# A change to a kernel

A Trainium2 kernel in raw Bass. Each change is traced through the code before it is run; then its result is given, and at the end why.

## The inputs

From the reference program:

~~~python
kernel_name = 'mk_flamingo_gated_d1_seqx_r4_e39b7e'
~~~

The reference program's inputs, by name, type and shape:

~~~text
x: float32 [8, 512, 256]
ctx_1024: float32 [8, 1601, 256]
g_xattn: float32 [1]
g_ffn: float32 [1]
L0_xattn_Wq: float32 [256, 256]
L0_xattn_Wk: float32 [256, 256]
L0_xattn_Wv: float32 [256, 256]
L0_xattn_Wo: float32 [256, 256]
L0_ffn_router_w: float32 [8, 256]
L0_ffn_w1: float32 [8, 256, 1024]
L0_ffn_w2: float32 [8, 1024, 256]
~~~

## The kernel

This version passes the check below. Parts that the changes do not touch are left out, as marked.

~~~python
from contextlib import ExitStack
import numpy as np
import concourse.bass as bass
from concourse import mybir
ALU = mybir.AluOpType
ACT = mybir.ActivationFunctionType
AX = mybir.AxisListType
F32 = mybir.dt.float32
BF16 = mybir.dt.bfloat16
I32 = mybir.dt.int32
U32 = mybir.dt.uint32
SP_ENGINE = mybir.EngineType.SP
DVE_ENGINE = mybir.EngineType.DVE
P = 128
B, N, D = 8, 512, 256
L = 1601
H = 16
DH = D // H
E, HID = 8, 1024
EPS = 1e-5
# ... lines 21 to 41 stand in the diff
PAD_ROWS = N + BLK
REGION = TOKENS + BLK
SPARE = E * REGION
NBLK = (2 * TOKENS) // BLK + E - 1
HC = HID // P
LOADS = 16 * 2 * BLOCKS
FILL_AT = {
    1: ("next", "k", 0), 3: ("next", "k", 1), 4: ("tail", "o_turn", 3), 5: ("tail", "attn_turn", 1),
    7: ("tail", "out_proj", 0), 9: ("tail", "out_proj", 1), 11: ("next", "k", 2), 13: ("next", "k", 3),
    15: ("next", "k", 4), 16: ("cur", "o_turn", 0), 18: ("next", "k", 5), 19: ("tail", "row_turn", 0),
    20: ("tail", "row_turn", 1), 22: ("tail", "logits", 0), 24: ("next", "k", 6), 26: ("next", "k", 7),
# ... lines 53 to 71 stand in the diff
EARLY_SPLIT = [piece for piece in EARLY if piece[0] in ("k", "q")]
EARLY_COPIED = [piece for piece in EARLY if piece[0] not in ("k", "q")]
BANKS_EARLY = 8
# ... lines 75 to 83 left out
class Iteration:
    def __init__(self, b, tail=True, cur=True, nxt=True):
        self.b, self.tail, self.cur, self.next = b, tail, cur, nxt
# ... lines 87 to 90 left out
        self.number = {(name, i): n for n, (_, name, i) in enumerate(order)}
# ... lines 92 to 95 left out
    def fill(self, s):
        if s not in self.table:
            return None
        kind, name, i = self.table[s]
# ... lines 100 to 109 stand in the diff
        c = i if name == "q" else KC + i
        return c, ORDER.index(c), columns(name, i)
    def made(self, name, i):
        return self.base + self.number[(name, i)] + 1
# ... lines 114 to 120 left out
def wait(eng, sem, value):
    if not (isinstance(value, int) and value <= 0):
        eng.wait_ge(sem, value)
def wait_apart(eng, sem, value, passed):
    eng.wait_ge(sem, value)
    eng.sem_inc(passed, 1)
class Chain:
    def __init__(self, eng, sem, before):
        self.eng, self.sem, self.n, self.any = eng, sem, before, False
    def __call__(self, ins):
        self.n, self.any = self.n + 1, True
        ins.then_inc(self.sem, 1)
    def settle(self):
        if self.any:
            self.eng.wait_ge(self.sem, self.n)
# ... lines 136 to 143 stand in the diff
    w1_all, w2_all, pads_in, expert_in = (keep[name] for name in ("w1_all", "w2_all", "pads_in", "expert_in"))
    x_rows = x.rearrange("b (t p) c -> b p t c", p=P)
    out_rows = out[0:TOKENS, :].rearrange("(b t p) c -> b p t c", p=P, t=NT)
    ctx_rows = ctx_t.rearrange("b (k p) l -> b p k l", p=P)
    def sb(name, shape, dt=F32):
        return ctx.enter_context(nc.sbuf_tensor(name, shape, dt))
    def sem(name):
        return ctx.enter_context(nc.semaphore(name))
    def under(weights, at, shape, dt=F32):
        n = int(np.prod(shape)) * (2 if dt == BF16 else 4) // 4
        names = " ".join("abcdef"[0:len(shape)])
# ... lines 155 to 173 stand in the diff
    x2 = sb("x2", [P, NT, D])
    routed_rows = sb("routed_rows", [P, 2, NT, ROW])
    parts = sb("parts", [P, 2, 3, N], BF16)
    resid = sb("resid", [P, 2, N])
    o_acc = sb("o_acc", [P, N])
    row_t = sb("row_t", [P, KC, N])
    projections = sb("projections", [P, 4, KC, D])
    wq_sb, wk_sb, wv_sb, wo_sb = (projections[:, i, :, :] for i in range(4))
# ... lines 182 to 184 left out
    tgx = sb("tgx", [P, 1])
    tgf = sb("tgf", [P, 1])
    negmax = sb("negmax", [P, 4, 2])
    z = sb("z", [P, RING, GH])
    rz = sb("rz", [P, RING, GH])
# ... lines 190 to 196 left out
    minus_half = sb("minus_half", [P, NT])
# ... lines 198 to 212 left out
    blocks_i = sb("blocks_i", [P, E], I32)
    blocks_of = sb("blocks_of", [P, E])
    ones_e = sb("ones_e", [P, E])
# ... lines 216 to 225 stand in the diff
    half_cols = [slice(half * N // 2, (half + 1) * N // 2) for half in range(2)]
    scores = ctx.enter_context(nc.psum_tensor("scores", [P, 2 * SLOTS, N], F32))
    acc = ctx.enter_context(nc.psum_tensor("acc", [P, N], F32))
    spare = ctx.enter_context(nc.psum_tensor("spare", [P, N], F32))
# ... lines 230 to 236 left out
    stack_in = [sem(f"stack_in_{g}") for g in range(G)]
    x_loaded = sem("x_loaded")
    ctx_loaded = sem("ctx_loaded")
    x2_loaded = sem("x2_loaded")
    scores_ready = sem("scores_ready")
    negmax_ready = sem("negmax_ready")
# ... lines 243 to 248 stand in the diff
    fill_taken = sem("fill_taken")
    early_ctx = [sem(f"early_ctx_{c}") for c in range(KCHUNK)]
    early_k_in = [sem(f"early_k_in_{half}") for half in range(2)]
    early_q_in = sem("early_q_in")
# ... lines 253 to 255 left out
    early_stored = [sem(f"early_stored_{at}") for at in range(CHUNKS)]
# ... lines 257 to 296 left out
    keep.update(room=room, projections=projections, q_stack=q_stack, parts=parts, row_t=row_t, scores=scores, spare=spare,
                plan_step=plan_step, rows_out=rows_out, x2_stored=x2_stored, last_placed=last_placed)
    passed_sp, passed_dve, passed_pool = (sem(f"passed_{e}") for e in ("sp", "dve", "pool"))
# ... lines 300 to 304 left out
    def load_w2(eng, e):
        eng.dma_start(w2_all[:, e * HC * D:(e + 1) * HC * D].rearrange("p (k c) -> p k c", k=HC),
                      w2[e].rearrange("(k p) c -> p k c", p=P)).then_inc(expert_in[e], 16)
    def load_q_block(eng, arrived, b, g, blk):
# ... lines 309 to 315 stand in the diff
    def stacks_by(b, g):
        return b * LOADS - (LOADS if b > 0 and g == 0 else 0)
    HALFWAY = KCOLS[KCHUNK // 2]
    def store_early(eng, name, i):
        at = EARLY_SPLIT.index((name, i))
        eng.wait_ge(parts_ready, at + 1)
        if name == "q":
            eng.dma_start(q_parts_dram[0, :, i * P:(i + 1) * P, :].rearrange("s p n -> p s n"),
                          early_parts[:, at, :, :]).then_inc(early_stored[at], 16)
        else:
            m, i = i // KCHUNK, i % KCHUNK
            eng.dma_start(k_parts_dram[0, :, m * P:(m + 1) * P, KCOLS[i]:KCOLS[i + 1]].rearrange("s p n -> p s n"),
                          early_parts[:, at, :, 0:KCOLS[i + 1] - KCOLS[i]]).then_inc(early_stored[at], 16)
    def stored_early(eng, *pieces):
        for piece in pieces:
            eng.wait_ge(early_stored[EARLY_SPLIT.index(piece)], 16)
    @block.sync
    def _(sp):
# ... lines 334 to 348 left out
        def load_x(it):
            sp.wait_ge(fill_taken, it.made("x_turn", 1))
            sp.dma_start(x_in[:, :, :], x_rows[it.b + 2]).then_inc(x_loaded, 16)
        def load_ctx(it):
            sp.wait_ge(fill_taken, it.made("v", VF - 1))
            sp.dma_start(ctx_sb[:, :, :], ctx_rows[it.b + 2]).then_inc(ctx_loaded, 16)
        def first():
            sp.dma_start(x_in[:, :, :], x_rows[0]).then_inc(x_loaded, 16)
            for c in range(KCHUNK):
                cols = slice(KCOLS[c], KCOLS[c + 1])
                sp.dma_start(ctx_sb[:, :, cols], ctx_rows[0][:, :, cols]).then_inc(early_ctx[c], 16)
# ... lines 360 to 363 left out
            stored_early(sp, ("k", 0), ("k", 1))
            for blk in range(BLOCKS):
                load_k_block(sp, early_k_in[0], 0, 0, blk, slice(0, HALFWAY))
# ... lines 367 to 373 stand in the diff
            sp.dma_start(x_in[:, :, :], x_rows[1]).then_inc(x_loaded, 16)
        def run(it):
            b = it.b
            if b == 0:
                sp.wait_ge(fill_taken, it.made("own_v", VF - 1))
                sp.dma_start(ctx_sb[:, :, :], ctx_rows[1]).then_inc(ctx_loaded, 16)
# ... lines 380 to 386 stand in the diff
                    wait(sp, stack_in[g], stacks_by(b, g))
                for c in ORDER[0:KCHUNK]:
                    store_parts(it, c)
            if b == 0:
                load_stacks(0, 3)
            if it.tail:
                sp.wait_ge(fill_taken, it.made("out_proj", 1))
                sp.dma_start(out_rows[b - 1], x2[:, :, :]).then_inc(x2_stored, 16)
# ... lines 395 to 397 left out
            if it.cur:
# ... lines 399 to 401 left out
                sp.dma_start(x2[:, :, :], x_rows[b]).then_inc(x2_loaded, 16)
            if it.ahead:
                load_x(it)
            if it.next:
                stores = CHUNKS // 2 * 16
# ... lines 407 to 418 stand in the diff
        def load_w1_behind(group):
            for e in range(E):
                if W1_BEHIND[e] == group:
                    load_w1(sp, e)
        def write_pads():
            sp.dma_start(routed[SPARE:SPARE + BLK, :], pad_row[:, :]).then_inc(pads_in, 16)
            sp.wait_ge(pads_known, 1)
            for e in range(E):
                at = nc.values_load(plan[0:1, e + 2 * NBLK:e + 2 * NBLK + 1], engines=[SP_ENGINE], min_val=0,
                                    max_val=SPARE - PAD_ROWS)
                sp.dma_start(routed[bass.ds(at, PAD_ROWS), :].rearrange("(k p) c -> p k c", p=P),
                             pad_row[:, :].unsqueeze(1).to_broadcast([P, PAD_ROWS // P, ROW])).then_inc(pads_in, 16)
        def last():
            b = B - 1
# ... lines 433 to 439 stand in the diff
            sp.wait_ge(vz_ready, B * STEPS)
            sp.wait_ge(pv_done, B * STEPS)
            for e in range(E):
# ... lines 443 to 445 left out
            sp.dma_start(out_rows[b], x2[:, :, :]).then_inc(x2_stored, 16)
# ... lines 447 to 450 left out
    def _(pe):
# ... lines 452 to 459 left out
        def project_k(bank, i, halves):
            m, c = i // KCHUNK, i % KCHUNK
            for k in halves:
                mm = pe.matmul(bank[:, 0:KCOLS[c + 1] - KCOLS[c]], wk_sb[:, k, m * P:(m + 1) * P],
# ... lines 464 to 474 stand in the diff
                pe.transpose(bank[:, 0:P], ones[:, :], ident[:, :])
        def first():
            pe.wait_ge(constants, 1)
            keep_warm(acc, WARM_TURNS)
            for n, (name, i) in enumerate(EARLY):
# ... lines 480 to 497 left out
                bank = early_bank(n)
# ... lines 499 to 507 left out
        def fill(it, name, i, halves):
# ... lines 509 to 555 left out
            if 1 in halves:
                mm.then_inc(fill_ready, 1)
        def first_logits(it):
            pe.wait_ge(fill_taken, it.made("logits", 0) - 1)
            for t in range(NT // 2):
# ... lines 561 to 597 stand in the diff
                if it.cur:
                    unit_scores(it.b, s, 0)
                for f, halves in it.halves(s):
                    fill(it, *f, halves)
# ... lines 602 to 605 left out
                if s >= 2 and it.cur:
                    weigh(it.b, s - 2)
                if s < 2 and it.tail:
                    weigh(it.b - 1, STEPS + s - 2)
        def last():
            b = B - 1
            fills = Iteration(b, nxt=False)
            def project(t, k):
                return pe.matmul(scores[:, 2 + (t + 2) % NT, 0:D], attn_t[:, k, t * P:(t + 1) * P], wo_sb[:, k, :],
# ... lines 615 to 625 stand in the diff
                pe.wait_ge(acc_taken, B * G + half)
                for t in half_tiles[half]:
                    mm = pe.transpose(scores[:, half, t * P:(t + 1) * P], o_acc[:, t * P:(t + 1) * P], ident[:, :])
# ... lines 629 to 669 left out
    def _(act):
        def first():
# ... lines 672 to 677 left out
            for n, (name, i) in enumerate(EARLY):
                act.wait_ge(early_ready, n + 1)
                bank = early_bank(n)
                if name in ("q", "k"):
                    cols = columns(name, i)
                    act.activation(early_parts[:, EARLY_SPLIT.index((name, i)), 0, 0:cols], bank[:, 0:cols], ACT.Copy,
                                   scale=D ** -0.5 if name == "q" else 1.0).then_inc(high_ready, 1)
                elif name == "x_turn":
                    act.copy(x_t[:, i, :], bank[:, :]).then_inc(early_copied, 1)
                else:
                    act.copy(v_ones[0][:, 2 * i:2 * i + 2, :, 0:DH],
                             bank[:, :].rearrange("p (t h c) -> p t h c", t=2, h=H)).then_inc(early_copied, 1)
            act.wait_ge(gates_in, 32)
            act.wait_ge(tanh_ready, 1)
            act.activation(tgx[:, :], gx[:, :], ACT.Tanh).then_inc(tanh_ready, 1)
            act.activation(tgf[:, :], gf[:, :], ACT.Tanh).then_inc(tanh_ready, 1)
        def take(it, name, i):
            b = it.b
            if name in ("q", "k"):
                c, at, n = it.chunk(name, i)
                act.wait_ge(fill_ready, it.made(name, i))
                wait(act, parts_stored[c % 2], (b * (CHUNKS // 2) + at // 2) * 16)
                act.activation(parts[:, c % 2, 0, 0:n], spare[:, 0:n], ACT.Copy,
                               scale=D ** -0.5 if name == "q" else 1.0).then_inc(high_ready, 1)
            elif name in ("v", "own_v"):
# ... lines 703 to 712 stand in the diff
            elif name == "logits":
                act.wait_ge(fill_taken, it.made("logits", 0))
                act.activation(prob[:, 1, :, :], prob[:, 0, :, :], ACT.Exp).then_inc(route_exp, 1)
        def last():
            for half in range(2):
                act.wait_ge(last_attn_turned, half + 1)
                act.copy(attn_t[:, 1, half_cols[half]], scores[:, half, half_cols[half]]).then_inc(last_attn_copied, 1)
            for half, k in ((0, 0), (0, 1), (1, 0)):
                act.wait_ge(last_rows_turned, 2 * half + k + 1)
                act.copy(row_t[:, k, half_cols[half]], scores[:, 2 * half + k, half_cols[half]]).then_inc(last_row_t_by_act, 1)
            act.wait_ge(last_logits_shifted, 1)
            act.activation(prob[:, 1, :, :], prob[:, 0, :, :], ACT.Exp).then_inc(route_exp, 1)
        def run(it):
            b = it.b
            for s in range(STEPS):
                if b == 0 and s < RING:
# ... lines 729 to 751 stand in the diff
        first()
        over_batches(act, run)
# ... lines 754 to 766 stand in the diff
            chain(dve.tensor_reduce(top[:, k, :], values, AX.X, ALU.max))
            yield
            chain(dve.tensor_tensor(tmp[:, 0, :, :], values, bc(top[:, k, :]), ALU.is_equal))
# ... lines 770 to 777 left out
        def first():
# ... lines 779 to 790 left out
            for at, (name, i) in enumerate(EARLY_SPLIT):
                n = EARLY.index((name, i))
                cols = columns(name, i)
# ... lines 794 to 802 left out
        def take(it, name, i):
# ... lines 804 to 808 left out
            elif name in ("q", "k"):
                c, at, n = it.chunk(name, i)
# ... lines 811 to 814 left out
            elif name == "o_turn":
                of = spare[:, :].rearrange("p (t j c) -> p t j c", t=NT, j=GH)
                dve.reciprocal(rden[:, :, :], of[:, :, :, DH]).then_inc(rden_ready, 1)
                dve.wait_ge(rden_ready, b * G + i + 1 if i < G - 1 else b * G)
                dve.tensor_tensor(attn[:, :, i * GH * DH:(i + 1) * GH * DH].rearrange("p t (j c) -> p t j c", j=GH),
                                  of[:, :, :, 0:DH], rden[:, :, :].unsqueeze(3).to_broadcast([P, NT, GH, DH]),
                                  ALU.mult).then_inc(fill_taken, 1)
            elif name == "out_proj":
# ... lines 823 to 826 left out
                dve.scalar_tensor_tensor(out=view, in0=spare[:, :], scalar=tgx[:, 0:1], in1=view,
                                         op0=ALU.mult, op1=ALU.add).then_inc(fill_taken, 1)
            elif name == "logits":
                lg = spare[:, 0:NT * E].rearrange("p (t e) -> p t e", t=NT)
                dve.tensor_reduce(top[:, 7, :], lg, AX.X, ALU.max).then_inc(logits_max, 1)
                dve.wait_ge(logits_max, b)
                dve.tensor_tensor(prob[:, 0, :, :], lg, bc(top[:, 7, :]), ALU.subtract).then_inc(fill_taken, 1)
            elif name == "pads":
# ... lines 835 to 840 stand in the diff
        def route(b, chain):
            dve.wait_ge(route_exp, b)
            chain(dve.tensor_reduce(top[:, 6, :], prob[:, 1, :, :], AX.X, ALU.add))
# ... lines 844 to 872 left out
        def place_rows(it, chain):
            dve.wait_ge(fill_taken, it.made("prefix", 0))
# ... lines 875 to 883 left out
            chain(dve.tensor_copy(routed_rows[:, :, :, D + 1].bitcast(U32),
                                  token[:, :].unsqueeze(1).to_broadcast([P, 2, NT])))
            yield
# ... lines 887 to 918 stand in the diff
                    if p == 1 and it.tail and s in (OUT + 1, OUT + 2):
                        for t in range(2 * (s - OUT - 1), 2 * (s - OUT)):
                            dve.bn_stats(stats2[:, t, :], x2[:, t, :]).then_inc(stats2_done, 1)
# ... lines 922 to 947 left out
        def last():
            b = B - 1
            reciprocals(b, STEPS - 1)
            dve.wait_ge(pv_done, B * STEPS)
            for cols in half_cols:
                dve.tensor_copy(o_acc[:, cols], acc[:, cols]).then_inc(acc_taken, 1)
            for half in range(2):
                turned_o = scores[:, half, :].rearrange("p (t j c) -> p t j c", t=NT, j=GH)
                tiles = slice(2 * half, 2 * half + 2)
                dve.wait_ge(last_o_turned, half + 1)
                dve.reciprocal(rden[:, tiles, :], turned_o[:, tiles, :, DH]).then_inc(rden_ready, 1)
                dve.wait_ge(rden_ready, B * G + half)
                dve.tensor_tensor(attn[:, tiles, (G - 1) * GH * DH:].rearrange("p t (j c) -> p t j c", j=GH),
                                  turned_o[:, tiles, :, 0:DH], rden[:, tiles, :].unsqueeze(3).to_broadcast([P, 2, GH, DH]),
                                  ALU.mult).then_inc(last_attn_ready, 1)
            dve.wait_ge(x2_loaded, B * 16)
            for half in range(2):
                for t in half_tiles[half]:
                    dve.wait_ge(last_projected, t + 1)
                    dve.scalar_tensor_tensor(out=x2[:, t, :], in0=scores[:, 2 + (t + 2) % NT, 0:D], scalar=tgx[:, 0:1],
                                             in1=x2[:, t, :], op0=ALU.mult, op1=ALU.add).then_inc(last_x2_ready, 1)
                for t in half_tiles[half]:
                    dve.wait_ge(last_x2_ready, t + 1)
                    dve.bn_stats(stats2[:, t, :], x2[:, t, :]).then_inc(stats2_done, 1)
                for t in half_tiles[half]:
# ... lines 973 to 982 left out
            dve.tensor_copy(row_t[:, 1, half_cols[1]], scores[:, 3, half_cols[1]]).then_inc(last_row_t_by_dve, 1)
            logits = spare[:, 0:NT * E].rearrange("p (t e) -> p t e", t=NT)
            dve.wait_ge(last_logits_ready, 1)
            dve.tensor_reduce(top[:, 7, :], logits, AX.X, ALU.max).then_inc(logits_max, 1)
            dve.wait_ge(logits_max, B)
# ... lines 988 to 1044 left out
    def _(pool):
# ... lines 1046 to 1063 left out
        def one_over_deviation(mv, rstd, step, before):
            pool.tensor_scalar(rstd[:, 0, :], mv[:, :, 1], EPS, None, ALU.add).then_inc(step, 1)
            pool.wait_ge(step, before + 1)
            pool.tensor_tensor(rstd[:, 1, :], rstd[:, 0, :], minus_half[:, :], ALU.pow).then_inc(step, 1)
# ... lines 1068 to 1071 left out
        def first():
# ... lines 1073 to 1076 left out
            for blk in range(BLOCKS):
                load_q_block(pool, early_q_in, 0, 0, blk)
            for i in range(KCHUNK, 2 * KCHUNK):
                store_early(pool, "k", i)
            store_early(pool, "q", 1)
# ... lines 1082 to 1101 stand in the diff
                    weigh_values(b - 1, STEPS - 1)
                if it.tail and s == OUT + 4:
                    wait_apart(pool, mv2_ready, b * NT, passed_pool)
                    one_over_deviation(mv2, rstd2, rstd2_step, (b - 1) * 2)
                    pool.wait_ge(rows_out, (b - 1) * 2 * NT * 16 + 16)
                if it.tail and s in (OUT + 4, OUT + 5):
                    by_row(ALU.subtract, routed_rows[:, 1, :, :], x2, mv2[:, :, 0], s - OUT - 4).then_inc(centred2, 1)
                if it.tail and s in (OUT + 5, OUT + 6):
                    pool.wait_ge(centred2, 2 * b)
                    by_row(ALU.mult, routed_rows[:, 0, :, :], routed_rows[:, 1, :, :], rstd2[:, 1, :], s - OUT - 5).then_inc(rows_ready, 1)
                if it.tail and s in (OUT + 6, OUT + 7):
                    pool.wait_ge(rows_ready, 2 * b)
                    by_row(ALU.mult, routed_rows[:, 1, :, :], routed_rows[:, 1, :, :], rstd2[:, 1, :], s - OUT - 6).then_inc(rows1_ready, 1)
# ... lines 1115 to 1123 left out
                if f and f[0] in ("q", "k"):
                    name, i = f
                    c, at, n = it.chunk(name, i)
# ... lines 1127 to 1130 left out
                if f and f[0] in ("q", "k"):
                    name, i = f
                    c, at, n = it.chunk(name, i)
# ... lines 1134 to 1144 left out
        def last():
            b = B - 1
            weigh_values(b, STEPS - 1)
            for half in range(2):
                tiles = slice(2 * half, 2 * half + 2)
# ... lines 1150 to 1153 left out
            for half in range(2):
                tiles = slice(2 * half, 2 * half + 2)
# ... lines 1156 to 1168 left out
def experts(nc, ctx, block, keep, routed, out):
    ident, plan, w1_all, w2_all = (keep[name] for name in ("ident", "plan", "w1_all", "w2_all"))
# ... lines 1171 to 1175 left out
    def sb(name, shape, dt=F32):
        return ctx.enter_context(nc.sbuf_tensor(name, shape, dt))
    def sem(name):
        return ctx.enter_context(nc.semaphore(name))
    rows = keep["parts"][:, :, :, :].rearrange("p s k n -> p (s k n)").bitcast(F32)[:, 0:2 * ROW].rearrange("p (s c) -> p s c", s=2)
# ... lines 1181 to 1192 left out
    turned = sem("turned")
# ... lines 1194 to 1210 left out
    def _(sp):
# ... lines 1212 to 1214 left out
        def load(j, slot):
            at = nc.values_load(plan[0:1, bass.ds(j + NBLK, 1)], engines=[SP_ENGINE], min_val=0, max_val=SPARE)
# ... lines 1217 to 1325 left out
    def _(pool):
# ... lines 1327 to 1329 left out
        pool.wait_ge(keep["x2_stored"], B * 16)
        pool.wait_ge(keep["rows_out"], B * 2 * NT * 16 + 16)
# ... lines 1332 to 1338 left out
        add(0, 0)
        over_blocks(pool, lambda j, slot, last: add(j, slot))
        pool.wait_ge(added, NBLK * 16)
# ... lines 1342 to 1348 stand in the diff
                                    ("plan", 3 * NBLK, I32), ("w1_all", E * KC * HID, F32),
                                    ("w2_all", E * HC * D, F32))}
        for name in ("built", "pads_in"):
            keep[name] = ctx.enter_context(nc.semaphore(name))
        keep["expert_in"] = [ctx.enter_context(nc.semaphore(f"expert_in_{e}")) for e in range(E)]
# ... lines 1354 to 1357 left out
def kernel(**inputs):
    import numpy as np
    import concourse.bacc as bacc
# ... lines 1361 to 1370 stand in the diff
        ("wk_t", turned(inputs["L0_xattn_Wk"])),
        ("wv_t", turned(inputs["L0_xattn_Wv"])),
        ("wo_t", turned(inputs["L0_xattn_Wo"])),
        ("router_t", turned(inputs["L0_ffn_router_w"])),
# ... lines 1375 to 1384 left out
~~~

## The check

Each version is built for the chip and then run in the instruction-level simulator with its race detector on. The run must end, and the outputs must be finite and agree with the reference within bounds. A version can fail by a data race, a semaphore race, a deadlock, NaN or inf, wrong values, a read of memory that it has not written, or a refusal by the build. The simulator fills memory that was never written with NaN and refuses most reads of bytes that still belong to an earlier tile. The race detector takes semaphore waits and drains, with what follows from them, as order. Queue order serves between TensorE's matmuls and transposes, except in the row-tile case below; on another engine it does not order a compute instruction's write after an earlier compute instruction's read, whatever the distance. It also counts as data races, when nothing orders them, two engines on one PSUM bank and 32-partition quadrant, reads included; two matmuls from different row tiles of one tiling mode into one bank and quadrant; and two Pool instructions in which different Q7 cores both read or both write the same 16 partitions, the cores being counted from each operand's start partition. A wait on an engine's compute instruction covers its earlier compute instructions. Most reads of SBUF or PSUM bytes last written under another tensor's name are refused, padding included.

## Change 1, to the kernel above

~~~diff
--- before.py
+++ after.py
@@ -21,21 +21,28 @@
 PLAN_STEPS = 17
 KC = D // P
 NT = N // P
-LT = (L + P - 1) // P
+LT = L // P
+LAST_TILE = LT * P
+REST = L - 1 - LAST_TILE
+TAIL_ROWS = 32
+LONE = LAST_TILE + REST
+LONE_AT = LONE + H // 4 - 1
+LK = LONE_AT + TAIL_ROWS
+VT = LT + 2
 GH = 4
 G = H // GH
-STEPS = G * LT
-UNITS = 2 * STEPS
+GROUP_STEPS = LT + 1
+STEPS = G * GROUP_STEPS
 RING = 4
 SLOTS = 3
 K_PART = (0, 0, 0, 1, 1, 1, 2, 2)
 Q_PART = (0, 1, 2, 0, 1, 2, 0, 1)
 BLOCKS = len(K_PART)
 KCHUNK = 4
-KCOLS = [(L * i) // KCHUNK for i in range(KCHUNK + 1)]
+KCOLS = [(LK * i) // KCHUNK for i in range(KCHUNK + 1)]
 KCMAX = max(KCOLS[i + 1] - KCOLS[i] for i in range(KCHUNK))
 CHUNKS = KC + KC * KCHUNK
-VF = (LT + 1) // 2
+VF = VT // 2
 TOKENS = B * N
 ROW = D + 2
 BLK = 128
@@ -53,19 +60,32 @@
     27: ("next", "x_turn", 0), 28: ("next", "x_turn", 1), 29: ("cur", "o_turn", 1), 31: ("next", "q", 0),
     33: ("next", "q", 1), 35: ("next", "v", 0), 37: ("next", "v", 1), 38: ("tail", "prefix", 0),
     40: ("next", "v", 2), 42: ("next", "v", 3), 44: ("next", "v", 4), 46: ("next", "v", 5),
-    47: ("next", "v", 6), 48: ("cur", "attn_turn", 0), 49: ("cur", "o_turn", 2),
+    48: ("next", "v", 6), 49: ("cur", "attn_turn", 0), 50: ("cur", "o_turn", 2),
 }
 LAST_BATCH_FILL_AT = {**FILL_AT, 44: ("tail", "pads", 0)}
 HALVED = ("k", "q", "v", "own_v", "out_proj")
 LAST_V = (("v", VF - 1), ("own_v", VF - 1))
+def lone_groups(b, g):
+    if b == 0:
+        return range(g, g + 2) if g % 2 == 0 else range(0)
+    return range(G) if g == 0 else range(0)
+def units_of(b, s):
+    g, lt = s // GROUP_STEPS, s % GROUP_STEPS
+    return 2 if lt < LT or len(lone_groups(b, g)) else 1
+def units_by(b, s):
+    return sum(units_of(i, j) for i in range(b) for j in range(STEPS)) + sum(units_of(b, j) for j in range(s))
+def lone_units(b, g):
+    return sum(1 for i in range(b + 1) for j in range(G if i < b else g + 1) if len(lone_groups(i, j)))
+def units_by_group(b, g):
+    return units_by(b, g * GROUP_STEPS)
 FIRST_BATCH_FILL_AT = {
-    1: ("cur", "own_v", 3), 3: ("cur", "own_v", 4), 5: ("cur", "own_v", 5), 6: ("cur", "own_v", 6),
+    1: ("cur", "own_v", 3), 3: ("cur", "own_v", 4), 5: ("cur", "own_v", 5), 7: ("cur", "own_v", 6),
     11: ("next", "k", 0), 13: ("next", "k", 1), 15: ("next", "k", 2), 16: ("cur", "o_turn", 0),
     18: ("next", "k", 3), 20: ("next", "k", 4), 22: ("next", "k", 5), 24: ("next", "k", 6), 26: ("next", "k", 7),
     27: ("next", "x_turn", 0), 28: ("next", "x_turn", 1), 29: ("cur", "o_turn", 1), 31: ("next", "q", 0),
     33: ("next", "q", 1), 35: ("next", "v", 0), 37: ("next", "v", 1), 39: ("next", "v", 2), 41: ("next", "v", 3),
-    42: ("cur", "o_turn", 2), 44: ("next", "v", 4), 46: ("next", "v", 5), 47: ("next", "v", 6),
-    48: ("cur", "attn_turn", 0),
+    42: ("cur", "o_turn", 2), 44: ("next", "v", 4), 46: ("next", "v", 5), 48: ("next", "v", 6),
+    49: ("cur", "attn_turn", 0),
 }
 EARLY = (("k", 0), ("k", 1), ("x_turn", 0), ("x_turn", 1), ("k", 2), ("q", 0), ("k", 3), ("k", 4), ("k", 5), ("k", 6),
          ("k", 7), ("q", 1), ("v", 0), ("v", 1), ("v", 2))
@@ -100,10 +120,10 @@
         return (name, i) if {"tail": self.tail, "cur": self.cur, "next": self.next}[kind] else None
     def halves(self, s):
         now, after = self.fill(s), self.fill(s + 1)
-        begun = after and after[0] in HALVED and after not in LAST_V
+        begun = after and after[0] in HALVED
         assert not (begun and now) or now[0] in HALVED
         if now:
-            split = now[0] in HALVED and now not in LAST_V
+            split = now[0] in HALVED
             return [(now, (1,) if split else (0, 1))]
         return [(after, (0,))] if begun else []
     def chunk(self, name, i):
@@ -136,8 +156,6 @@
 def in_turn(chain, steps):
     chain.settle()
     next(steps, None)
-def rows_of(lt):
-    return min(P, L - lt * P)
 def attention_and_routing(nc, ctx, block, keep, x, ctx_t, g_xattn, g_ffn, wq_t, wk_t, wv_t, wo_t, router_t,
                           w1, w2, out, routed, q_parts_dram, k_parts_dram):
     ident, tri, ones, pad_row, plan = (keep[name] for name in ("ident", "tri", "ones", "pad_row", "plan"))
@@ -155,19 +173,23 @@
         flat = weights[:, at:at + n]
         return (flat.bitcast(dt) if dt != F32 else flat).rearrange(
             f"p ({names}) -> p {names}", **{"abcdef"[i]: n for i, n in enumerate(shape)})
-    GROUP_K, W1_SIZE, W2_SIZE = GH * L // 2, KC * HID, HC * D
+    GROUP_K, W1_SIZE, W2_SIZE = GH * LK // 2, KC * HID, HC * D
     k_at = [g * GROUP_K for g in range(G - 1)] + [E * W1_SIZE - GROUP_K]
-    k_stacks = [under(w1_all, at, [GH, L], BF16) for at in k_at]
-    ctx_sb = under(w1_all, (G - 1) * GROUP_K, [KC, L])
-    V_SIZE = LT * H * (DH + 1)
+    k_stacks = [under(w1_all, at, [GH, LK], BF16) for at in k_at]
+    ctx_sb = under(w1_all, (G - 1) * GROUP_K, [KC, LK])
+    V_SIZE = VT * H * (DH + 1)
     v_at = [RING * GH * N, E * W2_SIZE - V_SIZE]
     probs = under(w2_all, 0, [RING, GH, N])
-    v_ones = [under(w2_all, at, [LT, H, DH + 1]) for at in v_at]
+    v_ones = [under(w2_all, at, [VT, H, DH + 1]) for at in v_at]
     W1_BEHIND = [max([g + 1 for g in range(G) if k_at[g] < (e + 1) * W1_SIZE and e * W1_SIZE < k_at[g] + GROUP_K] or [1])
                  for e in range(E)]
     W2_EARLY = [e for e in range(E) if e * W2_SIZE >= v_at[0] and (e + 1) * W2_SIZE <= v_at[1]]
     q_stack = sb("q_stack", [P, G, GH, N], BF16)
     vz = sb("vz", [P, RING, GH, 32])
+    lone_probs = sb("lone_probs", [P, N])
+    lone_vz = sb("lone_vz", [P, H, DH + 1])
+    lone_rz = sb("lone_rz", [P, 1])
+    own_rows = sb("own_rows", [P, 2, H])
     room = sb("room", [P, 4, NT * D])
     x_in, attn = (room[:, i, :].rearrange("p (t c) -> p t c", t=NT) for i in (0, 2))
     x_t, attn_t = (room[:, i, :].rearrange("p (k n) -> p k n", k=KC) for i in (1, 3))
@@ -216,10 +238,8 @@
     last_of = sb("last_of", [P, E])
     pad_at = sb("pad_at", [P, E])
     number = sb("number", [P, NBLK])
-    past = sb("past", [P, NBLK, E])
-    expert_f = sb("expert_f", [P, NBLK])
-    first_f = sb("first_f", [P, NBLK])
-    row_f = sb("row_f", [P, NBLK])
+    past = room[:, 1, 0:NBLK * E].rearrange("p (n e) -> p n e", e=E)
+    expert_f, first_f, row_f = (room[:, 1, (E + i) * NBLK:(E + i + 1) * NBLK] for i in range(3))
     early_parts = under(w2_all, 0, [CHUNKS, 3, N], BF16)
     EARLY_PART = 3 * N // 2
     half_tiles = [range(2 * half, 2 * half + 2) for half in range(2)]
@@ -243,6 +263,9 @@
     exp_done = sem("exp_done")
     rz_ready = sem("rz_ready")
     vz_ready = sem("vz_ready")
+    lone_rz_ready = sem("lone_rz_ready")
+    lone_vz_ready = sem("lone_vz_ready")
+    own_rows_step = sem("own_rows_step")
     pv_done = sem("pv_done")
     acc_taken = sem("acc_taken")
     fill_ready = sem("fill_ready")
@@ -309,7 +332,7 @@
         eng.dma_start(q_stack[slice(blk, P, BLOCKS), g, :, :],
                       q_parts_dram[b % 2, Q_PART[blk], g * GH * DH:(g + 1) * GH * DH, :].rearrange(
                           "(h c) n -> c h n", c=DH)).then_inc(arrived, 16)
-    def load_k_block(eng, arrived, b, g, blk, cols=slice(0, L)):
+    def load_k_block(eng, arrived, b, g, blk, cols=slice(0, LK)):
         eng.dma_start(k_stacks[g][slice(blk, P, BLOCKS), :, cols],
                       k_parts_dram[b % 2, K_PART[blk], g * GH * DH:(g + 1) * GH * DH, cols].rearrange(
                           "(h c) n -> c h n", c=DH)).then_inc(arrived, 16)
@@ -367,7 +390,7 @@
             store_early(sp, "k", 3)
             stored_early(sp, ("k", 2), ("k", 3))
             for blk in range(BLOCKS):
-                load_k_block(sp, early_k_in[1], 0, 0, blk, slice(HALFWAY, L))
+                load_k_block(sp, early_k_in[1], 0, 0, blk, slice(HALFWAY, LK))
             stored_early(sp, ("q", 0))
             load_stacks(0, 1)
             sp.wait_ge(early_copied, KC)
@@ -380,7 +403,7 @@
                 stored_early(sp, ("q", 1), *(("k", i) for i in range(KCHUNK, 2 * KCHUNK)))
                 load_stacks(0, 2)
             if it.cur and b > 0:
-                wait(sp, scores_ready, b * UNITS)
+                wait(sp, scores_ready, units_by(b, 0))
                 load_stacks(b, 3)
             if it.next:
                 for g in range(G):
@@ -407,12 +430,12 @@
                 store_parts(it, 0)
                 wait_apart(sp, parts_stored[0], (b + 1) * stores, passed_sp)
                 wait_apart(sp, parts_stored[1], (b + 1) * stores - 16, passed_sp)
-                sp.wait_ge(scores_ready, b * UNITS + 2 * LT)
+                sp.wait_ge(scores_ready, units_by_group(b, 1))
                 load_stacks(b + 1, 0)
                 store_parts(it, 1)
                 wait_apart(sp, parts_stored[1], (b + 1) * stores, passed_sp)
                 for g in range(1, G - 1):
-                    sp.wait_ge(scores_ready, b * UNITS + (g + 1) * 2 * LT)
+                    sp.wait_ge(scores_ready, units_by_group(b, g + 1))
                     load_stacks(b + 1, g)
             if it.ahead:
                 load_ctx(it)
@@ -433,7 +456,7 @@
             for e in W2_EARLY:
                 load_w2(sp, e)
             for group in range(1, G + 1):
-                sp.wait_ge(scores_ready, b * UNITS + group * 2 * LT)
+                sp.wait_ge(scores_ready, units_by_group(b, group))
                 load_w1_behind(group)
                 if group == G - 1:
                     write_pads()
@@ -464,11 +487,16 @@
                                ctx_sb[:, k, KCOLS[c]:KCOLS[c + 1]], start=(k == 0), stop=(k == KC - 1))
             return mm
         def project_v(bank, i, halves):
-            for lt in (2 * i + h for h in halves if 2 * i + h < LT):
-                r = rows_of(lt)
+            for lt in (2 * i + h for h in halves):
+                cols = slice((lt % 2) * D, (lt % 2 + 1) * D)
                 for k in range(KC):
-                    mm = pe.matmul(bank[0:r, (lt % 2) * D:(lt % 2 + 1) * D], ctx_sb[:, k, lt * P:lt * P + r],
-                                   wv_sb[:, k, :], start=(k == 0), stop=(k == KC - 1))
+                    if lt == LT:
+                        for twice in range(2):
+                            mm = pe.matmul(bank[REST * twice:REST * (twice + 1), cols], ctx_sb[:, k, LAST_TILE:LAST_TILE + REST],
+                                           wv_sb[:, k, :], start=(k == 0), stop=(k == KC - 1))
+                    else:
+                        rows = ctx_sb[:, k, lt * P:(lt + 1) * P] if lt < LT else ctx_sb[:, k, LONE_AT:LONE_AT + 1].to_broadcast([P, P])
+                        mm = pe.matmul(bank[:, cols], rows, wv_sb[:, k, :], start=(k == 0), stop=(k == KC - 1))
             return mm
         def keep_warm(bank, turns):
             for _ in range(turns):
@@ -561,37 +589,60 @@
                 for k in range(KC):
                     pe.matmul(spare[:, t * E:(t + 1) * E], row_t[:, k, t * P:(t + 1) * P],
                               router_sb[:, k, :], start=(k == 0), stop=(k == KC - 1))
+        def stack_here(b, g):
+            wait(pe, stack_in[g], stacks_by(b + 1, g))
+            if b == 0 and g == 0:
+                pe.wait_ge(early_q_in, 16 * BLOCKS)
+                pe.wait_ge(early_k_in[0], 16 * BLOCKS)
         def unit_scores(b, s, p):
-            u = 2 * s + p
-            g, lt = s // LT, s % LT
+            if p >= units_of(b, s):
+                return
+            g, lt = s // GROUP_STEPS, s % GROUP_STEPS
+            u = units_by(b, s) + p
             if lt == 0 and p == 0:
-                wait(pe, stack_in[g], stacks_by(b + 1, g))
-                if b == 0 and g == 0:
-                    pe.wait_ge(early_q_in, 16 * BLOCKS)
-                    pe.wait_ge(early_k_in[0], 16 * BLOCKS)
+                stack_here(b, g)
             if b == 0 and g == 0 and p == 0 and lt == HALFWAY // P:
                 pe.wait_ge(early_k_in[1], 16 * BLOCKS)
-            wait(pe, exp_done, b * UNITS + (u - SLOTS + 1 if u >= SLOTS else (-1, 0, -2)[u]))
-            if b == 0 and u < SLOTS:
+            if lt == LT and p == 1:
+                for of in lone_groups(b, g):
+                    stack_here(b, of)
+            wait(pe, exp_done, u - SLOTS + 1)
+            if u < SLOTS:
                 held = EARLY[u * 2 + 1 + BANKS_EARLY]
                 if held in EARLY_SPLIT:
                     pe.wait_ge(early_split, EARLY_SPLIT.index(held) + 1)
                 else:
                     pe.wait_ge(early_copied, EARLY_COPIED.index(held) + 1)
-            for j in (2 * p, 2 * p + 1):
-                r = rows_of(lt)
-                mm = pe.matmul(scores[0:r, 2 * (u % SLOTS) + j % 2, :], k_stacks[g][:, j, lt * P:lt * P + r],
-                               q_stack[:, g, j, :], start=True, stop=True)
+            bank = 2 * (u % SLOTS)
+            if lt < LT:
+                for j in (2 * p, 2 * p + 1):
+                    mm = pe.matmul(scores[:, bank + j % 2, :], k_stacks[g][:, j, lt * P:(lt + 1) * P],
+                                   q_stack[:, g, j, :], start=True, stop=True)
+            elif p == 0:
+                for j in range(GH):
+                    mm = pe.matmul(scores[REST * (j % 2):REST * (j % 2 + 1), bank + j // 2, :],
+                                   k_stacks[g][:, j, LAST_TILE:LAST_TILE + REST], q_stack[:, g, j, :], start=True, stop=True)
+            else:
+                groups = lone_groups(b, g)
+                for of in groups:
+                    for j in range(GH):
+                        mm = pe.matmul(scores[32 * j:32 * j + TAIL_ROWS, bank, :],
+                                       k_stacks[of][:, j, LONE_AT - of:LONE_AT - of + TAIL_ROWS], q_stack[:, of, j, :],
+                                       start=(of == groups[0]), stop=(of == groups[-1]))
             mm.then_inc(scores_ready, 1)
         def weigh(b, s):
-            lt = s % LT
-            r = rows_of(lt)
+            g, lt = s // GROUP_STEPS, s % GROUP_STEPS
             pe.wait_ge(vz_ready, b * STEPS + s + 1)
             if lt == 0:
-                wait(pe, acc_taken, b * G + s // LT)
+                wait(pe, acc_taken, b * G + g)
             for j in range(GH):
-                mm = pe.matmul(acc[32 * j:32 * j + 32, :], vz[0:r, s % RING, j, :], probs[0:r, s % RING, j, :],
-                               start=(lt == 0), stop=(lt == LT - 1))
+                mm = pe.matmul(acc[32 * j:32 * j + 32, :], vz[:, s % RING, j, :],
+                               probs[:, s % RING, j if lt < LT else j // 2, :], start=(lt == 0), stop=False)
+            if lt == LT:
+                pe.wait_ge(lone_vz_ready, lone_units(b, g))
+                for j in range(GH):
+                    mm = pe.matmul(acc[32 * j:32 * j + DH + 1, :], lone_vz[:, g * GH + j, :], lone_probs[:, :],
+                                   start=False, stop=True)
             mm.then_inc(pv_done, 1)
         def run(it):
             for s in range(STEPS):
@@ -615,11 +666,11 @@
                                  start=(k == 0), stop=(k == KC - 1))
             weigh(b, STEPS - 2)
             pe.wait_ge(fill_taken, fills.base + fills.fills)
-            pe.wait_ge(exp_done, B * UNITS - 2)
+            pe.wait_ge(exp_done, units_by(B, 0) - 2)
             for t in half_tiles[0]:
                 project(t, 0)
             weigh(b, STEPS - 1)
-            pe.wait_ge(exp_done, B * UNITS)
+            pe.wait_ge(exp_done, units_by(B, 0))
             for t in half_tiles[1]:
                 project(t, 0)
             for half in range(2):
@@ -703,10 +754,8 @@
                 act.wait_ge(fill_ready, it.made(name, i))
                 if (name, i) == ("v", 0) and b > 0:
                     act.wait_ge(vz_ready, b * STEPS)
-                m = min(2, LT - 2 * i)
-                r = rows_of(2 * i) if m == 1 else P
-                act.copy(v_ones[(b + 1 if name == "v" else b) % 2][0:r, 2 * i:2 * i + m, :, 0:DH],
-                         spare[0:r, 0:m * D].rearrange("p (t h c) -> p t h c", t=m, h=H)).then_inc(fill_taken, 1)
+                act.copy(v_ones[(b + 1 if name == "v" else b) % 2][:, 2 * i:2 * i + 2, :, 0:DH],
+                         spare[:, :].rearrange("p (t h c) -> p t h c", t=2, h=H)).then_inc(fill_taken, 1)
             elif name == "x_turn":
                 act.wait_ge(fill_ready, it.made(name, i))
                 act.copy(x_t[:, i, :], spare[:, :]).then_inc(fill_taken, 1)
@@ -729,23 +778,23 @@
                     for at in range(CHUNKS):
                         if s * GH * N < (at + 1) * EARLY_PART and at * EARLY_PART < (s + 1) * GH * N:
                             act.wait_ge(early_stored[at], 16)
-                if s < STEPS - 1 and it.fill(s) and it.fill(s)[0] != "logits":
+                if s < STEPS - 1 and it.fill(s) and it.fill(s)[0] != "logits" and it.fill(s) not in LAST_V:
                     take(it, *it.fill(s))
                 if s == LOGITS + 1 and it.tail:
                     take(it, "logits", 0)
                 if not it.cur:
                     continue
-                for p in range(2):
-                    u = 2 * s + p
-                    lt = s % LT
-                    r = rows_of(lt)
-                    act.wait_ge(negmax_ready, b * UNITS + u + 1)
+                for p in range(units_of(b, s)):
+                    u = units_by(b, s) + p
+                    act.wait_ge(negmax_ready, u + 1)
                     if p == 0:
                         wait(act, pv_done, b * STEPS + s - RING + 1)
-                    for j in (2 * p, 2 * p + 1):
-                        e = act.activation(probs[0:r, s % RING, j, :], scores[0:r, 2 * (u % SLOTS) + j % 2, :],
-                                           ACT.Exp, bias=negmax[0:r, u % 4, j % 2:j % 2 + 1],
-                                           accum_out=z[0:r, s % RING, j:j + 1])
+                    alone = s % GROUP_STEPS == LT and p == 1
+                    for j in (2 * p,) if alone else (2 * p, 2 * p + 1):
+                        e = act.activation(lone_probs[:, :] if alone else probs[:, s % RING, j, :],
+                                           scores[:, 2 * (u % SLOTS) + j % 2, :],
+                                           ACT.Exp, bias=negmax[:, u % 4, j % 2:j % 2 + 1],
+                                           accum_out=z[:, s % RING, j:j + 1])
                     e.then_inc(exp_done, 1)
                 if s == STEPS - 1 and it.fill(s):
                     take(it, *it.fill(s))
@@ -754,13 +803,29 @@
         last()
     @block.vector
     def _(dve):
-        for tile, value in ((v_ones[0][:, :, :, DH], 1.0), (v_ones[1][:, :, :, DH], 1.0), (vz[:, :, :, :], 0.0), (minus_half[:, :], -0.5),
+        for tile, value in ((v_ones[0][:, 0:LT, :, DH], 1.0), (v_ones[1][:, 0:LT, :, DH], 1.0), (vz[:, :, :, :], 0.0), (minus_half[:, :], -0.5),
                             (zero[:, :], 0.0), (seen[:, :], 0.0), (ones_e[:, :], 1.0)):
             dve.memset(tile, value).then_inc(dve_setup, 1)
         for e in range(E):
             dve.memset(region_at[:, e:e + 1], float(e * REGION)).then_inc(dve_setup, 1)
             dve.memset(first_of[:, e:e + 1], float(E - e)).then_inc(dve_setup, 1)
         dve.wait_ge(dve_setup, DVE_SETUP)
+        own = Chain(dve, own_rows_step, 0)
+        own(dve.memset(own_rows[:, :, :], 0.0))
+        own.settle()
+        own(dve.memset(own_rows[0:REST, 0, 0::2], 1.0))
+        own(dve.memset(own_rows[REST:P, 0, 1::2], 1.0))
+        for g in reversed(range(G)):
+            for j in range(GH):
+                own(dve.memset(own_rows[32 * j:32 * j + g + 1, 1, g * GH + j:g * GH + j + 1], 1.0))
+            own.settle()
+            if g:
+                for j in range(GH):
+                    own(dve.memset(own_rows[32 * j:32 * j + g, 1, g * GH + j:g * GH + j + 1], 0.0))
+        own.settle()
+        for tiles in v_ones:
+            own(dve.tensor_copy(tiles[:, LT:VT, :, DH], own_rows[:, :, :]))
+        own.settle()
         def bc(ap):
             return ap.unsqueeze(2).to_broadcast([P, NT, E])
         def pick(chain, k, values, free):
@@ -835,6 +900,10 @@
                 dve.tensor_tensor(pad_at[:, :], spare[:, 0:E], region_at[:, :], ALU.add).then_inc(fill_taken, 1)
                 dve.wait_ge(fill_taken, it.made("pads", 0))
                 dve.tensor_copy(plan[:, 2 * NBLK:2 * NBLK + E], pad_at[:, :]).then_inc(pads_known, 1)
+            elif name in ("v", "own_v"):
+                dve.tensor_tensor(v_ones[(b + 1 if name == "v" else b) % 2][:, LT:VT, :, 0:DH],
+                                  spare[:, :].rearrange("p (t h c) -> p t h c", t=2, h=H),
+                                  own_rows[:, :, :].unsqueeze(3).to_broadcast([P, 2, H, DH]), ALU.mult).then_inc(fill_taken, 1)
             elif name == "prefix":
                 dve.tensor_tensor(slot[:, :, :], spare[:, 0:NT * E].rearrange("p (t e) -> p t e", t=NT),
                                   region_at[:, :].unsqueeze(1).to_broadcast([P, NT, E]), ALU.add).then_inc(fill_taken, 1)
@@ -887,32 +956,36 @@
             chain(dve.tensor_scalar(token[:, :], token[:, :], float(N), None, ALU.add))
             yield
         def reciprocals(b, s):
-            r = rows_of(s % LT)
-            dve.wait_ge(exp_done, b * UNITS + 2 * s + 2)
-            dve.reciprocal(rz[0:r, s % RING, :], z[0:r, s % RING, :]).then_inc(rz_ready, 1)
+            dve.wait_ge(exp_done, units_by(b, s + 1))
+            sums = z[:, s % RING, :]
+            if s % GROUP_STEPS == LT:
+                sums = z[:, s % RING, 0:2].unsqueeze(2).to_broadcast([P, 2, 2])
+            dve.reciprocal(rz[:, s % RING, :], sums).then_inc(rz_ready, 1)
+            if s % GROUP_STEPS == LT and units_of(b, s) == 2:
+                dve.reciprocal(lone_rz[:, :], z[:, s % RING, 2:3]).then_inc(lone_rz_ready, 1)
         def take_acc(b, g):
-            dve.wait_ge(pv_done, b * STEPS + (g + 1) * LT)
+            dve.wait_ge(pv_done, b * STEPS + (g + 1) * GROUP_STEPS)
             dve.tensor_copy(o_acc[:, :], acc[:, :]).then_inc(acc_taken, 1)
         def run(it):
             b = it.b
             for s in range(STEPS):
                 for p in range(2):
-                    if it.cur:
-                        u = 2 * s + p
-                        r = rows_of(s % LT)
-                        dve.wait_ge(scores_ready, b * UNITS + u + 1)
-                        dve.tensor_reduce(negmax[0:r, u % 4, :], scores[0:r, 2 * (u % SLOTS):2 * (u % SLOTS) + 2, :],
+                    if it.cur and p < units_of(b, s):
+                        u = units_by(b, s) + p
+                        n = 1 if s % GROUP_STEPS == LT and p == 1 else 2
+                        dve.wait_ge(scores_ready, u + 1)
+                        dve.tensor_reduce(negmax[:, u % 4, 0:n], scores[:, 2 * (u % SLOTS):2 * (u % SLOTS) + n, :],
                                           AX.X, ALU.max, negate=True).then_inc(negmax_ready, 1)
                     if p == 1 and s == 1 and it.tail:
                         take_acc(b - 1, G - 1)
-                    if p == 1 and it.cur and s in (LT + 1, 2 * LT + 1, 3 * LT + 1):
-                        take_acc(b, s // LT - 1)
+                    if p == 1 and it.cur and s in (GROUP_STEPS + 1, 2 * GROUP_STEPS + 1, 3 * GROUP_STEPS + 1):
+                        take_acc(b, s // GROUP_STEPS - 1)
                     if p == 1 and s == 0 and it.tail:
                         reciprocals(b - 1, STEPS - 1)
                     if p == 1 and s > 0 and it.cur:
                         reciprocals(b, s - 1)
                     f = it.fill(s)
-                    if f and f[0] not in ("v", "own_v", "x_turn") and p == (f[0] in ("q", "k")):
+                    if f and (f[0] not in ("v", "own_v", "x_turn") or f in LAST_V) and p == (f[0] in ("q", "k")):
                         take(it, *f)
                     if p == 1 and it.tail and s == OUT:
                         dve.wait_ge(fill_taken, it.made("out_proj", 1))
@@ -1082,20 +1155,26 @@
             pool.dma_start(out[TOKENS:TOKENS + P, :], pad_row[:, 0:D]).then_inc(rows_out, 16)
             pool.wait_ge(early_copied, len(EARLY_COPIED))
         def weigh_values(b, s):
-            g, lt = s // LT, s % LT
-            r = rows_of(lt)
+            g, lt = s // GROUP_STEPS, s % GROUP_STEPS
             pool.wait_ge(rz_ready, b * STEPS + s + 1)
             wait(pool, pv_done, b * STEPS + s - RING + 1)
-            pool.tensor_tensor(vz[0:r, s % RING, :, 0:DH + 1], v_ones[b % 2][0:r, lt, g * GH:(g + 1) * GH, :],
-                               rz[0:r, s % RING, :].unsqueeze(2).to_broadcast([r, GH, DH + 1]),
+            pool.tensor_tensor(vz[:, s % RING, :, 0:DH + 1], v_ones[b % 2][:, lt, g * GH:(g + 1) * GH, :],
+                               rz[:, s % RING, :].unsqueeze(2).to_broadcast([P, GH, DH + 1]),
                                ALU.mult).then_inc(vz_ready, 1)
+            if lt == LT and units_of(b, s) == 2:
+                groups = lone_groups(b, g)
+                heads = slice(groups[0] * GH, (groups[-1] + 1) * GH)
+                pool.wait_ge(lone_rz_ready, lone_units(b, g))
+                pool.tensor_tensor(lone_vz[:, heads, :], v_ones[b % 2][:, LT + 1, heads, :],
+                                   lone_rz[:, :].unsqueeze(2).to_broadcast([P, len(groups) * GH, DH + 1]),
+                                   ALU.mult).then_inc(lone_vz_ready, 1)
         def run(it):
             b = it.b
             for s in range(STEPS):
                 if s == 0 and it.cur and b > 0:
                     pool.wait_ge(fill_taken, it.base)
                 if it.cur and s >= 1:
-                    if s <= LT and ("own_v", (s - 1) // 2) in it.number:
+                    if s <= GROUP_STEPS and ("own_v", (s - 1) // 2) in it.number:
                         pool.wait_ge(fill_taken, it.made("own_v", (s - 1) // 2))
                     weigh_values(b, s - 1)
                 if it.tail and s == 0:
@@ -1342,7 +1421,7 @@
 def flamingo_block(nc, x, ctx_t, g_xattn, g_ffn, wq_t, wk_t, wv_t, wo_t, router_t, w1, w2, out):
     routed = nc.dram_tensor("routed", (SPARE + BLK, ROW), F32, kind="Internal").ap()
     q_parts_dram = nc.dram_tensor("q_parts", (2, 3, D, N), BF16, kind="Internal").ap()
-    k_parts_dram = nc.dram_tensor("k_parts", (2, 3, D, L), BF16, kind="Internal").ap()
+    k_parts_dram = nc.dram_tensor("k_parts", (2, 3, D, LK), BF16, kind="Internal").ap()
     with ExitStack() as ctx:
         keep = {name: ctx.enter_context(nc.sbuf_tensor(name, [P, n], dt))
                 for name, n, dt in (("ident", P, F32), ("tri", P, F32), ("ones", P, F32), ("pad_row", ROW, F32),
@@ -1361,10 +1440,13 @@
     from concourse.bass_utils import run_bass_kernel_spmd
     def turned(a):
         return np.ascontiguousarray(np.swapaxes(np.asarray(a), -1, -2))
+    def lone_apart(a):
+        gap = np.zeros((B, D, LK - L), a.dtype)
+        return np.concatenate([a[:, :, 0:LONE], gap[:, :, 0:LONE_AT - LONE], a[:, :, LONE:], gap[:, :, LONE_AT - LONE:]], axis=2)
     nc = bacc.Bacc("TRN2", target_bir_lowering=False, num_devices=1)
     given = [
         ("x", np.ascontiguousarray(inputs["x"])),
-        ("ctx_t", turned(inputs["ctx_1024"])),
+        ("ctx_t", lone_apart(turned(inputs["ctx_1024"]))),
         ("g_xattn", np.ascontiguousarray(inputs["g_xattn"])),
         ("g_ffn", np.ascontiguousarray(inputs["g_ffn"])),
         ("wq_t", turned(inputs["L0_xattn_Wq"])),
~~~

### Trace

1. Hunks in order.
- Constants: `LT` 12, `REST` 64, `LONE` 1600, `LONE_AT` 1603, `LK` 1635, `VT` 14, `GROUP_STEPS` 13, `STEPS` 52 as before; `KCOLS` is 0, 408, 817, 1226, 1635.
- Fill tables: last v fill moved to 48 (`own_v` 6 to 7) and halved; `lone_groups`, `units_of`, `units_by`.
- Layout of `w1_all` and `w2_all`; new `lone_probs`, `lone_vz`, `lone_rz`, `own_rows`; `past` and three rows moved into `room[:, 1]`; three semaphores.
- SP: waits by `units_by_group`, loads `LK` wide.
- PE: `project_v`, `unit_scores`, `weigh`, `last`.
- ACT: copies and exps over 128 rows, `lone_probs`.
- DVE: `own_rows` setup, v take for `LAST_V`, `reciprocals`. Pool: `lone_vz`.
- DRAM and host: `k_parts` is `LK` wide; `lone_apart` inserts zeros.

2. Layout. `GROUP_K` = 4*1635//2 = 3270 words. Stacks sit at 0, 3270, 6540 and 13114; `ctx_sb` is 9810..13080, below 13114. `V_SIZE` = 14*272 = 3808, so `v_ones` are 8192..12000 and 12576..16384; `early_parts` ends at 7680 and `probs` at 8192. `W2_EARLY` keeps experts 4 and 5 (end 12288 < 12576). `W1_BEHIND` becomes 1,2,2,3,3,1,4,4, each behind the last stack it covers, if it covers one. No overlap among the stacks and `ctx_sb`, nor of the `v_ones` with `early_parts` or `probs`.

3. Space. New tensors: 2048 + 1088 + 4 + 128 = 3268 bytes per partition. Removed: 71*8*4 + 3*71*4 = 3124. Growth is 144 bytes before padding. The printed large tensors come to about 209,500 bytes with the new ones, against the Trainium skill's SBUF page figure of about 208 KiB (212,992) usable. The small tensors are partly left out, so the total cannot be formed; the change plainly offsets nearly all of its own growth. Some risk stays.

4. Host columns. Real keys are 0..1599, zeros 1600..1602, the lone key at 1603, zeros to 1634. Chunks are at most 409 columns, inside a bank. All `LK` columns of `k_parts_dram` are stored and loaded. `HALFWAY` 817 gives `HALFWAY // P` = 6; tile 5 ends at 768, tile 6 waits for `early_k_in[1]`. No unwritten column.

5. Fills. Does halving `LAST_V` lose a half? At 47 there is no fill, so half 0 of v 6 starts; 48 does half 1; 49 is `attn_turn`. In batch 0 half 0 is at 6, half 1 at 7. No halved fills are adjacent. `o_turn` 2 at 50 comes after `take_acc` at 40 and before the next at step 1 of the following batch. `own_v` 6 is awaited at s = 13, where tiles 12 and 13 are first read.

6. Last v projection. For lt 12 the outputs are partitions 0:64 and 64:128, columns 0:256. The two starts at k = 0 are in different quadrants, so neither clears the other's bits (Trainium skill, PSUM page). Tile 13 uses columns 256:512 after tile 12's groups have finished. A zero-step stationary puts the lone v row on all partitions; K is 128, so there are no differing row tiles.

7. Taking v 6. ACT skips `it.fill(s) not in LAST_V`, and DVE takes it at p = 0 with one `fill_taken` increment. The common head of DVE `take` is left out; `o_turn` in the same chain shows no wait of its own before its first read of `spare` although it needs one. Does DVE overwrite values Pool still reads? v 6 follows v 5 through the spare bank, back to v 0, where ACT waits for `vz_ready` at `b * STEPS`; that covers Pool's earlier lone multiply too.

8. `own_rows`. Plane 0 has even heads on 0:64, odd on 64:128. In plane 1, for g = 3, rows 32j..32j+3 become 1, a settle follows, then 32j..32j+2 become 0, leaving row 32j+3. For g = 0 only row 32j remains. Overlapping writes have `own.settle()` between them, and the copy into column DH follows the settle after the last memset. Starts are 0, 32, 64, 96.

9. Unit counts. Batch 0 has 96 + 4 + 2 = 102 units, others 101; total 102 + 7*101 = 809. DVE, ACT and PE use the same global u, so slots rotate correctly over one-unit steps. PE waits for `exp_done` u-2, so unit u-3 has left its banks. Unit 25, the first lone one, waits for 23. DVE's `negmax` slot u%4 is free since exp u-3 is done. At u = 0, 1, 2 the wait vanishes and the early-bank waits serve.

10. Ending. `project` for tiles 0 and 1 uses banks 4 and 5 after `exp_done` 807. Units 806, 807 and 808 have slots 2, 0, 1: banks 4,5 free at 807, banks 2,3 only at 809, where the second half waits. The new slot phase fits.

11. Tail scores. Heads 0,1 fill both halves of the first bank, 2,3 the second. ACT writes `probs` 0 and 1, and `weigh` reads `j // 2`. `reciprocals` broadcasts z as 0,0,1,1. Zeros in `own_rows` drop the other head's rows. The output of that reciprocal is [P,4] and the input [P,2,2]: counts are equal at four, but a builder shape check could object; the Trainium skill does not say. Every row is written, so no NaN enters.

12. Lone scores. For group `of`, columns start at 1603-of, so row `of` of each quadrant holds the lone key, others add zeros. The first group starts each quadrant, later ones accumulate. The last column used is 1634. `stack_here` waits for each stack. In batch 0 step 12 needs stack 1, loaded in `first`; step 38 needs stack 3, loaded after fills of about step 18. In b > 0, stack 3 is issued once scores of b-1 end, well before step 12. No cycle. Overwriting loads wait for `units_by_group`, which counts the lone unit that read them.

13. Lone weights. PE waits for `lone_vz_ready` at `lone_units`: 1,1,2,2 in batch 0, then 3 throughout batch 1. That follows Pool, then `lone_rz_ready`, then DVE's `exp_done` on the lone unit, so `lone_probs` is written. Could step 38 overwrite `lone_probs` read by the weigh of step 25? ACT waits for `pv_done` 35 first. In batch 1 it waits for 61 > 52. Pool's rewrite of `lone_vz` has the same bound. DVE's rewrite of `lone_rz` follows ACT's exp, which follows that `pv_done` and so Pool's read.

14. Accumulation. `acc` starts at lt 0 only; the 17-row lone matmuls have `start=False` and add at set bits. `pv_done` rides on the last, so `take_acc` sees the sum.

15. `room[:, 1]`. `past` and the rows need 11*71 = 781 of 1024 words. This is `x_t`, last read for the queries of batch 7 during batch 6. The plan lines and the experts' use of `room` are left out; experts' row loads need plan values made from these, which orders dependent writes.

16. Weighing. No fault is found. The riskiest new access is ACT's rewrite of `lone_probs` over several groups' use, closed by `wait(act, pv_done, b * STEPS + s - RING + 1)`. What remains is the unseen space total, the reciprocal's shapes and the `room` alias. The forecast is a pass.

Verdict before the run: it passes the check (chance of passing: 77 in 100).

### Result

The version passed the check.

## Why change 1 passed

A near version failed with a data race:

~~~text
PsumBankConflict: PSUM bank conflict (core 0): PE WRITE(scores) and the earlier Activation READ(scores) both use PSUM bank 2, partitions 0-31, and nothing orders them: the earlier instruction is Activation instruction #1766 and engine PE is only synchronized with Activation instructions through #1765.
Prior Instruction I-10491 : ACT Activation wait:S[pv_done]>=412 out=[dt.float32@w2_all_set+6144:[[16384, 128], [1, 512]], dt.float32@z_set+12:[[16, 128], [1, 1]]] in=[dt.float32@scores_set+1024:[[3072, 128], [1, 512]], dt.float32@negmax_set:[[8, 128], [1, 1]], 1, 0] func=ActivationFunctionType.Exp 
[cut]
~~~

From that version to this one:

~~~diff
--- before.py
+++ after.py
@@ -663,5 +663,5 @@
             fills = Iteration(b, nxt=False)
             def project(t, k):
-                return pe.matmul(scores[:, 2 + t, 0:D], attn_t[:, k, t * P:(t + 1) * P], wo_sb[:, k, :],
+                return pe.matmul(scores[:, 2 + (t + 2) % NT, 0:D], attn_t[:, k, t * P:(t + 1) * P], wo_sb[:, k, :],
                                  start=(k == 0), stop=(k == KC - 1))
             weigh(b, STEPS - 2)
@@ -1038,5 +1038,5 @@
                 for t in half_tiles[half]:
                     dve.wait_ge(last_projected, t + 1)
-                    dve.scalar_tensor_tensor(out=x2[:, t, :], in0=scores[:, 2 + t, 0:D], scalar=tgx[:, 0:1],
+                    dve.scalar_tensor_tensor(out=x2[:, t, :], in0=scores[:, 2 + (t + 2) % NT, 0:D], scalar=tgx[:, 0:1],
                                              in1=x2[:, t, :], op0=ALU.mult, op1=ALU.add).then_inc(last_x2_ready, 1)
                 for t in half_tiles[half]:
~~~

The easiest place to break was the ending, where PE reuses score banks while ACT still reads the last unit. The change makes units uneven: 102 in batch 0 and 101 in the seven others, 809 in all. Unit 806 has slot 2 (banks 4, 5), unit 807 slot 0 (banks 0, 1), unit 808 slot 1 (banks 2, 3). By itself `pe.wait_ge(exp_done, units_by(B, 0) - 2)` makes sure only of units 0 to 806, and no wait before it covers unit 808. `scores[:, 2 + (t + 2) % NT, 0:D]` then puts tiles 0 and 1 in banks 4 and 5, and tiles 2 and 3 in banks 2 and 3 behind the wait for all 809.

The near version used `2 + t`, so tile 0 went to bank 2. Its message names the ACT read: `pv_done` >= 412 is 7*52 + 51 - 3, the last step, and `scores_set+1024` is bank 2, so this is unit 808's first exp. The PE write is likely `project(0, 0)`. PE was ordered only through #1765, likely unit 807's last exp, through `weigh(b, STEPS - 2)`. DVE's read moves with the bank.

The deciding rule comes from the stated check and the message: two engines on one bank and quadrant need an order. The Trainium skill's PSUM page says the chip raises an error for it.

The trace in hindsight. Step 10 decided it: its slots for units 806, 807 and 808 recount correctly, and it names banks 2 and 3 as free only at 809, exactly what the near version ignored. Step 16 instead ranks the `lone_probs` rewrite as riskiest; its closing wait, 35 at step 38 and 61 at batch 1's step 12, also holds.



The result settles step 3's open space total and step 11's doubt about a [P, 4] output against a [P, 2, 2] input. Step 7 rested on the left-out head of DVE's `take`, step 12 on left-out lines and "about step 18" for stack 3, and step 15 on the left-out plan and experts' lines.

To carry over. When a change alters how many units rotate through PSUM slots, recount the last units' slots modulo the ring, and check each later reuse of those banks against the exact count its wait reaches.
